# A change to a kernel

A Trainium2 kernel in raw Bass. Each change is traced through the code before it is run; then its result is given, and at the end why.

## The inputs

The reference program's inputs, by name, type and shape:

~~~text
L0_attn_x: float32 [4, 1024, 128]
L0_attn_qkv_w: float32 [128, 16, 192]
L0_attn_qkv_b: float32 [16, 192]
L0_attn_out_w: float32 [16, 64, 128]
L0_attn_out_b: float32 [128]
L0_ffn_w_gate: int32 [384, 128]
L0_ffn_w_up: int32 [384, 128]
L0_ffn_w_down: int32 [128, 384]
L1_attn_ln_w: float32 [128]
L1_attn_ln_b: float32 [128]
L1_attn_w_slow: float32 [128, 3088]
L1_attn_w_out: float32 [1024, 128]
L1_ffn_Wg: float32 [128, 8]
L1_ffn_W1: float32 [8, 128, 256]
L1_ffn_b1: float32 [8, 256]
L1_ffn_W2: float32 [8, 256, 128]
L1_ffn_b2: float32 [8, 128]
~~~

## The kernel

This version passes the check below. Parts that the changes do not touch are left out, as marked.

~~~python
from contextlib import ExitStack
import concourse.bass as bass
from concourse import mybir
F32 = mybir.dt.float32
F32R = mybir.dt.float32r
BF16 = mybir.dt.bfloat16
I32 = mybir.dt.int32
ALU = mybir.AluOpType
ACT = mybir.ActivationFunctionType
AX = mybir.AxisListType
P = 128
E = 128
B, S = 4, 1024
ROWS = S // P
H, D = 16, 64
PAIRS = H // 2
HID = 384
NHID = HID // P
X, XH, NXB = 8, 256, 2
TOP = 2
QG = 2
GB = ROWS // QG
# ... lines 23 to 27 left out
CREDIT = 1
SCORES = 2 * ROWS
FLIPS = GB + 2 * GB
def flips_before(qb):
    return qb if qb < GB else GB + 2 * (qb - GB)
def block_kernel(nc, x, qkv_w, qkv_b, out_w, out_b, w_gate, w_up, w_down, ln_w, ln_b, w_slow, w_out,
                 Wg, W1, b1, W2, b2, out):
    top = ExitStack()
    with top:
        def sem(name):
            return top.enter_context(nc.semaphore(name))
# ... lines 39 to 42 left out
        pair = [psum("pair0", [P, 1024]), psum("pair1", [P, 1024])]
# ... lines 44 to 46 left out
        x1 = sbuf("x1", [P, B, ROWS, E])
        ident = sbuf("ident", [P, P])
        columns = sbuf("columns", [P, COLUMNS])
        minus_half = sbuf("minus_half", [P, ROWS])
        eps = sbuf("eps", [P, ROWS])
        slow_sb = sbuf("slow_sb", [P, 3, H * D])
        beta_w = sbuf("beta_w", [P, H])
        wout_sb = sbuf("wout_sb", [P, PAIRS, E])
# ... lines 55 to 57 left out
        kept = pair, flip, accum, misc, x1, ident, columns, minus_half, eps
        late = slow_sb, beta_w, wout_sb, wg_sb, b2_sb, late_loaded
# ... lines 60 to 62 left out
def layer0(nc, sem, sbuf, kept, x, qkv_w, qkv_b, out_w, out_b, w_gate, w_up, w_down, ln_w, ln_b, w_slow, w_out, Wg, b1, b2, late):
    pair, flip, accum, misc, x1, ident, columns, minus_half, eps = kept
    slow_sb, beta_w, wout_sb, wg_sb, b2_sb, late_loaded = late
    bq8, bk = columns[:, 0:H], columns[:, H:2 * H]
    ctx = ExitStack()
    with ctx:
        def sb(name, shape, dt=F32):
            return sbuf(name, shape, dt, ctx)
# ... lines 71 to 75 left out
        outw_sb = sb("outw_sb", [P, PAIRS, E])
# ... lines 77 to 79 left out
        xn_all = sb("xn_all", [P, B, ROWS, E])
        xn = sb("xn", [P, ROWS, E])
        xnT = sb("xnT", [P, S])
        stats = sb("stats", [P, ROWS, 6])
        mv = sb("mv", [P, ROWS, 2])
        rstd = sb("rstd", [P, ROWS])
# ... lines 86 to 90 left out
        v_sb = sb("v_sb", [P, ROWS, 2 * D])
# ... lines 92 to 97 left out
        probs_T = sb("probs_T", [P, 2, ROWS, 512])
        att_T = sb("att_T", [P, PAIRS, S])
# ... lines 100 to 135 left out
        with nc.Block() as block:
            @block.sync
            def _(sp):
# ... lines 139 to 153 left out
                with sp.Fori(0, B) as b:
                    with sp.Fori(0, PAIRS) as n:
                        sp.wait_ge(v_made, b * PAIRS + n + CREDIT)
# ... lines 157 to 161 left out
            def _(pool):
# ... lines 163 to 186 left out
                pool.dma_start(wout_sb[:], w_out.rearrange("(n p) e -> p n e", p=P)).then_inc(late_loaded, 16)
                pool.dma_start(wg_sb[:], Wg).then_inc(late_loaded, 16)
                pool.dma_start(b2_sb[:], b2).then_inc(late_loaded, 16)
                with pool.Fori(0, B) as b:
# ... lines 191 to 193 left out
                    pool.tensor_tensor(xn[:], xn_all[:, bass.ds(b, 1), :, :].rearrange("p a r e -> p (a r) e"),
                                       zero[:].unsqueeze(1).broadcast_to([P, ROWS, E]), ALU.add).then_inc(xn_placed, 1)
                    pool.wait_ge(small_loaded, 32)
                    pool.tensor_tensor(x1[:, bass.ds(b, 1), :, :].rearrange("p a r e -> p (a r) e"),
                                       x1[:, bass.ds(b, 1), :, :].rearrange("p a r e -> p (a r) e"),
                                       outb_bc[:].unsqueeze(1).broadcast_to([P, ROWS, E]), ALU.add).then_inc(xob_ready, 1)
                    with pool.Fori(0, PAIRS) as n:
                        pool.wait_ge(pair_loaded, 80 * (b * PAIRS + n + 1))
# ... lines 202 to 205 left out
            def _(act):
# ... lines 207 to 209 left out
                def keep_part(it, n, h, c):
# ... lines 211 to 213 left out
                    act.activation((q_st, k_hi)[c][h][:], pair[h][:], ACT.Identity, bias=bias[:, bass.ds(2 * n + h, 1)]
                                   ).then_inc(hi_kept, 1)
                def softmax(it, qb, h):
                    i = 2 * qb + h
                    act.wait_ge(max_ready, it * SCORES + i + 1)
                    act.activation(probs[:, h, qb % 2, 0:P * (qb + 1)], pair[h][:, columns_of(qb)], ACT.Exp,
                                   bias=neg_max[:, i:i + 1], accum_out=row_sum[:, i:i + 1]).then_inc(probs_ready, 1)
                def keep_flip(it, qb, h):
# ... lines 222 to 225 left out
                    act.activation(probs_T[:, h, key0 + lo:key0 + qb + 1, at:at + P],
                                   flip[1][:, 0:P * (qb + 1 - lo)].rearrange("p (k q) -> p k q", q=P),
                                   ACT.Copy).then_inc(flip1_kept, 1)
                def keep_recip(it, g):
                    act.wait_ge(recip_flipped, it * QG + g + 1 + CREDIT)
                    act.wait_ge(att_kept, it * QG + g + CREDIT)
                    act.activation(recip_T[:], misc[:], ACT.Copy).then_inc(recipT_kept, 1)
# ... lines 233 to 236 left out
                def unit(it, n, more):
# ... lines 238 to 250 left out
                    for qb in range(5, ROWS - 1):
# ... lines 252 to 254 left out
                    for h in range(2):
                        if more:
                            keep_part(it + 1, n + 1, h, 0)
                        keep_flip(it, ROWS - 1, h)
# ... lines 259 to 264 left out
                with act.Fori(0, B) as b:
                    act.wait_ge(xn_flipped1, b + 1 + CREDIT)
                    act.activation(xnT[:, 512:1024], flip[1][:], ACT.Copy).then_inc(xnT_act, 1)
                    for c in range(2):
                        for h in range(2):
                            keep_part(b * PAIRS, 0, h, c)
                    for j in range(NHID):
                        act.wait_ge(gate_ready, b * NHID + j + 1)
                        act.wait_ge(hid_kept, b * NHID + j + CREDIT)
                        act.activation(act_gate[:], pair[0][:], ACT.Silu).then_inc(silu_ready, 1)
                    begin(b * PAIRS)
                    with act.Fori(0, PAIRS - 1) as n:
                        unit(b * PAIRS + n, n, True)
                    unit(b * PAIRS + PAIRS - 1, PAIRS - 1, False)
            @block.vector
            def _(dve):
# ... lines 281 to 286 left out
                with dve.Fori(0, B) as b:
                    dve.wait_ge(x_loaded, 16 * B)
                    rows = [x1[:, bass.ds(b, 1), r, :].rearrange("p a e -> p (a e)") for r in range(ROWS)]
                    for r in range(ROWS):
# ... lines 291 to 294 left out
                    for r in range(ROWS):
# ... lines 296 to 298 left out
                    for r in range(ROWS):
# ... lines 300 to 305 left out
                dve.tensor_copy(gate_T[:], pair[0][:, 0:HID]).then_inc(setup_copied, 1)
                dve.tensor_copy(up_T[:], pair[0][:, HID:2 * HID]).then_inc(setup_copied, 1)
                dve.tensor_copy(down_T[:], pair[1][:, 0:HID]).then_inc(setup_copied, 1)
                dve.tensor_copy(columns[:], pair[1][:, 512:512 + COLUMNS]).then_inc(setup_copied, 1)
# ... lines 310 to 313 left out
                def keep_rest(it, n, h, c):
# ... lines 315 to 317 left out
                    dve.scalar_tensor_tensor((q_st, k_lo)[c][h][rows, :], pair[h][rows, :], bias[rows, bass.ds(2 * n + h, 1)],
                                             (q_st, k_hi)[c][h][rows, :].bitcast(F32), ALU.add, ALU.subtract
                                             ).then_inc(lo_kept, 1)
                def maximum(it, qb, h):
                    i = 2 * qb + h
                    dve.wait_ge(scores_ready, it * SCORES + i + 1)
                    dve.tensor_reduce(out=neg_max[:, i:i + 1], in_=pair[h][:, columns_of(qb)], axis=AX.X,
# ... lines 325 to 352 left out
                def unit(it, n, more):
# ... lines 354 to 367 left out
                    for qb in range(5, ROWS - 1):
# ... lines 369 to 371 left out
                    for h in range(2):
                        if more:
                            keep_rest(it + 1, n + 1, h, 0)
                        keep_flip(it, ROWS - 1, h)
# ... lines 376 to 382 left out
                with dve.Fori(0, B) as b:
                    dve.wait_ge(xn_flipped0, b + 1)
                    dve.tensor_copy(xnT[:, 0:512], flip[0][:]).then_inc(xnT_dve, 1)
                    for c in range(2):
                        for h in range(2):
                            keep_rest(b * PAIRS, 0, h, c)
                    for j in range(NHID):
                        dve.wait_ge(silu_ready, b * NHID + j + 1)
                        dve.wait_ge(up_ready, b * NHID + j + 1)
                        dve.tensor_tensor(hid_T[:, j, :], pair[1][:], act_gate[:], ALU.mult).then_inc(hid_kept, 1)
                    begin(b * PAIRS, 0)
                    with dve.Fori(0, PAIRS - 1) as n:
                        unit(b * PAIRS + n, n, True)
                    unit(b * PAIRS + PAIRS - 1, PAIRS - 1, False)
# ... lines 397 to 402 left out
            def _(pe):
# ... lines 404 to 409 left out
                for w in range(2):
                    for j in range(NHID):
                        pe.transpose(pair[0][:, w * HID + j * P:w * HID + (j + 1) * P], raw_f[:, w, j * P:(j + 1) * P], ident[:])
                for j in range(NHID):
                    pe.transpose(pair[1][:, j * P:(j + 1) * P], raw_f[:, 2, j * P:(j + 1) * P], ident[:])
                pe.transpose(pair[1][:, 512:512 + COLUMNS], stage[:], ident[0:COLUMNS, 0:COLUMNS]).then_inc(setup_flipped, 1)
                pe.wait_ge(mask_made, 2)
                pe.wait_ge(setup_copied, 4)
                def project(it, h, c):
                    if c:
                        pe.wait_ge(lo_kept, 4 * it + h + 1)
                    for half in range(2):
                        last = pe.matmul(pair[h][:, 512 * half:512 * (half + 1)],
# ... lines 423 to 425 left out
                def project_values(it):
                    for r in range(ROWS):
# ... lines 428 to 430 left out
                def score(it, qb, h):
# ... lines 432 to 439 left out
                    for lo in range(0, L, 512):
                        w = max(2 * P, min(512, L - lo))
                        for k, part in enumerate((k_hi, k_lo)):
                            pe.matmul(pair[h][:, at + lo:at + lo + w], lhsT=q_st[h][:, P * qb:P * (qb + 1)],
                                      rhs=part[h][:, lo:lo + w], start=k == 0, stop=k == 1 and lo + 512 < L)
                    pe.matmul(pair[h][:, at + L - P:at + L], lhsT=ident_bf[:], rhs=mask[:], start=False, stop=True
                              ).then_inc(scores_ready, 1)
                def flip_probs(it, qb, h):
# ... lines 448 to 450 left out
                    for f, before, lo, hi in todo:
                        pe.wait_ge((flip0_kept, flip1_kept)[f], before)
# ... lines 453 to 463 left out
                def weigh(it, g):
                    done = it * FLIPS + flips_before(GB * (g + 1)) + CREDIT
                    pe.wait_ge(flip0_kept, done)
                    pe.wait_ge(flip1_kept, done)
# ... lines 468 to 480 left out
                def unit(it, more):
# ... lines 482 to 498 left out
                    for qb in range(5, ROWS - 1):
# ... lines 500 to 504 left out
                    for h in range(2):
                        if more:
                            pe.wait_ge(probs_ready, it * SCORES + 2 * (ROWS - 1) + h + 1 + CREDIT)
                            project(it + 1, h, 0)
                        flip_probs(it, ROWS - 1, h)
# ... lines 510 to 517 left out
                with pe.Fori(0, B) as b:
                    pe.wait_ge(xn_placed, b + 1)
                    pe.wait_ge(x1_kept, 2 * b + CREDIT)
                    for r in range(ROWS):
# ... lines 522 to 527 left out
                    pe.wait_ge(q_scaled, b * PAIRS + 1)
                    for c in range(2):
                        for h in range(2):
                            project(b * PAIRS, h, c)
                    for j in range(NHID):
                        for h, w_T in enumerate((gate_T, up_T)):
                            if j == 0:
                                pe.wait_ge(lo_kept, 4 * PAIRS * b + 2 + h + 1)
# ... lines 536 to 539 left out
                            for half in range(2):
                                last = pe.matmul(pair[h][:, 512 * half:512 * (half + 1)], lhsT=w_T[:, P * j:P * (j + 1)],
# ... lines 542 to 545 left out
                    begin(b * PAIRS)
                    with pe.Fori(0, PAIRS - 1) as n:
                        unit(b * PAIRS + n, True)
                    unit(b * PAIRS + PAIRS - 1, False)
                    pe.wait_ge(outw_loaded, 16)
                    pe.wait_ge(att_kept, (b + 1) * PAIRS * QG + CREDIT)
                    for r in range(ROWS):
                        dst = flip[r // GB][:, P * (r % GB):P * (r % GB + 1)]
                        for n2 in range(PAIRS):
                            pe.matmul(dst, lhsT=att_T[:, n2, P * r:P * (r + 1)], rhs=outw_sb[:, n2, :], start=n2 == 0, stop=False)
                        for j in range(NHID):
                            last = pe.matmul(dst, lhsT=hid_T[:, j, P * r:P * (r + 1)], rhs=down_T[:, P * j:P * (j + 1)],
                                             start=False, stop=j == NHID - 1)
                        if r % GB == GB - 1:
                            last.then_inc(branch_ready, 1)
def layer1(nc, sem, sbuf, kept, W1, W2, late, out):
    pair, flip, accum, misc, x1, ident, columns, minus_half, eps = kept
    slow_sb, beta_w, wout_sb, wg_sb, b2_sb, late_loaded = late
    b1_col, lnw_col, lnb_col = columns[:, 2 * H:2 * H + X * NXB], columns[:, COLUMNS - 2:COLUMNS - 1], columns[:, COLUMNS - 1:COLUMNS]
    HD = H * D
    PARTS = 3 * B
    XS = X // B
    PRODS = 2 * B - 1
    SUMS = B - 1
    STEPS = SUMS * (SUMS + 1) // 2 - SUMS
    HALVES = 2 * B
    ctx = ExitStack()
    with ctx:
        def sb(name, shape, dt=F32):
            return sbuf(name, shape, dt, ctx)
        w1_sb = sb("w1_sb", [P, X, XH])
        w2_sb = sb("w2_sb", [P, X, NXB, E])
        experts_loaded = sem("experts_loaded")
        stats1 = sb("stats1", [P, B, 6])
        mv_n, mv_h = sb("mv_n", [P, B, 2]), sb("mv_h", [P, B, 2])
        rstd_n, rstd_h = sb("rstd_n", [P, B]), sb("rstd_h", [P, B])
        nrm = sb("nrm", [P, B, E])
        hat = sb("hat", [P, B, E])
        nrm_T = sb("nrm_T", [P, B * P])
        h_T = sb("h_T", [P, B * P])
        small = sb("small", [P, B * (H + X)])
        sig = sb("sig", [P, 2, B * H])
        beta = sb("beta", [P, B, H])
        gate = sb("gate", [P, B, X])
        stat4 = sb("stat4", [P, 4, B])
        above = sb("above", [P, B, X, X])
        equal = sb("equal", [P, B, X, X])
        earlier = sb("earlier", [P, X, X])
        rank = sb("rank", [P, B, X])
        score = sb("score", [P, B, X])
        score_T = sb("score_T", [X, B * P])
        e_buf = sb("e_buf", [P, 2, HD])
# ... lines 598 to 603 stand in the diff
        kk = sb("kk", [P, B, H])
        qk = sb("qk", [P, B, H])
        U = sb("U", [P, B, B, H])
# ... lines 607 to 613 stand in the diff
        inv_step, varn_step = sem("inv_step"), sem("varn_step")
        varn_ready, rstdn_ready, varh_ready, rstdh_ready = sem("varn_ready"), sem("rstdn_ready"), sem("varh_ready"), sem("rstdh_ready")
        nrm_ready, hat_ready, resid_ready = sem("nrm_ready"), sem("hat_ready"), sem("resid_ready")
        nrm_flipped, hat_flipped, nrmT_kept, hT_kept = sem("nrm_flipped"), sem("hat_flipped"), sem("nrmT_kept"), sem("hT_kept")
        small_made, small_kept, beta_low, beta_exp = sem("small_made"), sem("small_kept"), sem("beta_low"), sem("beta_exp")
# ... lines 619 to 625 stand in the diff
        terms_ready, sum_step, sum_ready = sem("terms_ready"), sem("sum_step"), sem("sum_ready")
        out_flipped, outT_kept = sem("out_flipped"), sem("outT_kept")
        attn_ready, fin_ready, stored = sem("attn_ready"), sem("fin_ready"), sem("stored")
        out_v = out.rearrange("s (t p) e -> t p s e", p=P)
        def heads(ap):
            return ap.rearrange("p (h d) -> p h d", h=H)
        def rows_of(t):
            return x1[:, :, bass.ds(t, 1), :].rearrange("p s a e -> p s (a e)")
        def row_of(t, s):
            return x1[:, s, bass.ds(t, 1), :].rearrange("p a e -> p (a e)")
        def tiles(engine, body):
            body(0, True, False)
            with engine.Fori(1, ROWS - 1) as t:
                body(t, False, False)
            body(ROWS - 1, False, True)
        with nc.Block() as block:
            @block.sync
            def _(sp):
                sp.dma_start(w1_sb[:], W1.rearrange("x e h -> e x h")).then_inc(experts_loaded, 16)
                sp.dma_start(w2_sb[:], W2.rearrange("x (j p) e -> p x j e", p=P)).then_inc(experts_loaded, 16)
                with sp.Fori(0, ROWS) as t:
                    sp.wait_ge(fin_ready, t + 1)
                    sp.dma_start(out_v[t], rows_of(t)).then_inc(stored, 16)
                sp.wait_ge(stored, 16 * ROWS)
            @block.gpsimd
            def _(pool):
                pool.memset(earlier[:], 1.0).then_inc(earlier_step, 1)
                pool.wait_ge(earlier_step, 1)
                pool.affine_select(out=earlier[:], in_=earlier[:], compare_op=ALU.is_gt, fill=0.0, base=0,
                                   pattern=[[1, X], [-1, X]], channel_multiplier=0).then_inc(earlier_made, 1)
                def deviation(t, mv, rstd, ready, step, done):
                    pool.wait_ge(ready, t + 1)
                    pool.tensor_tensor(rstd[:], mv[:, :, 1], eps[:, 0:B], ALU.add).then_inc(varn_step, 1)
                    pool.wait_ge(varn_step, 2 * t + step)
                    pool.tensor_tensor(rstd[:], rstd[:], minus_half[:, 0:B], ALU.pow).then_inc(done, 1)
                def norm_deviation(t):
                    deviation(t, mv_n, rstd_n, varn_ready, 1, rstdn_ready)
                def hat_deviation(t):
# ... lines 664 to 668 left out
                def products(t, s, first):
                    dst = prod[s % 2]
                    pool.wait_ge(qk_kept, 2 * (B * t + s + 1))
                    if s >= 2 or not first:
                        pool.wait_ge(prod_used, B * t + s - 1)
                    if s:
                        pool.tensor_tensor(dst[:, 0:s, :], ks[:, 0:s, :],
                                           ks[:, s:s + 1, :].broadcast_to([P, s, HD]), ALU.mult).then_inc(prod_ready, 1)
                    pool.tensor_tensor(dst[:, s:2 * s + 1, :], ks[:, 0:s + 1, :],
                                       qs[:, s % 2:s % 2 + 1, :].broadcast_to([P, s + 1, HD]), ALU.mult).then_inc(prod_ready, 1)
# ... lines 679 to 694 left out
                    products(t, 1, first)
                    products(t, 2, first)
                    if not last:
                        hat_deviation(t + 1)
                    sums(t, 1)
                    products(t, 3, first)
                    if not last:
                        residual(t + 1)
                norm_deviation(0)
                hat_deviation(0)
                residual(0)
                tiles(pool, tile)
                sums(ROWS - 1, 2)
                sums(ROWS - 1, 3)
            @block.scalar
            def _(act):
                def begin(t):
                    act.wait_ge(nrm_flipped, t + 1)
                    act.activation(nrm_T[:], flip[0][:], ACT.Copy).then_inc(nrmT_kept, 1)
                    act.wait_ge(hat_flipped, t + 1)
                    act.activation(h_T[:], flip[1][:], ACT.Identity, bias=lnb_col, scale=lnw_col).then_inc(hT_kept, 1)
                    act.wait_ge(small_made, t + 1)
                    act.activation(small[:], flip[0][:, 0:B * (H + X)], ACT.Copy).then_inc(small_kept, 1)
                    act.wait_ge(small_kept, t + 1)
                    act.activation(sig[:, 0, :], small[:, 0:B * H], ACT.Relu, scale=-1.0).then_inc(beta_low, 1)
                    act.activation(sig[:, 1, :], small[:, 0:B * H], ACT.Abs).then_inc(beta_low, 1)
                    act.wait_ge(beta_low, 2 * t + 2)
                    act.activation(sig[:], sig[:], ACT.Exp, scale=-1.0).then_inc(beta_exp, 1)
                    act.wait_ge(logit_ready, t + 1)
                    act.activation(gate[:], gate[:], ACT.Exp).then_inc(gate_exp, 1)
                def exps(t, s, first):
                    for k in range(2):
                        act.wait_ge(part_ready, PARTS * t + 3 * s + k + 1)
                        if s or not first:
                            act.wait_ge(qk_kept, 2 * (B * t + s - 1) + k + 1)
                        act.activation(e_buf[:, k, :], pair[(3 * s + k) % 2][:], ACT.Relu, scale=-1.0).then_inc(low_ready, 1)
                        act.wait_ge(low_ready, 2 * (B * t + s) + k + 1)
# ... lines 732 to 740 stand in the diff
                        if e >= 2 or not first:
                            act.wait_ge(y_ready, X * t + e - 1)
                        act.activation(hid[:, e % 2, j, :], flip[j][:], ACT.Relu,
                                       bias=b1_col[:, NXB * e + j:NXB * e + j + 1]).then_inc(hid_kept, 1)
# ... lines 745 to 751 stand in the diff
                    if not first:
                        act.wait_ge(attn_ready, t)
                    act.activation(score_T[:], flip[1][0:X, :], ACT.Copy).then_inc(scoreT_kept, 1)
                def tile(t, first, last):
                    for s in range(B):
                        keep_values(t, s, first)
                        if s < B - 1:
                            exps(t, s + 1, first)
                        relus(t, XS * s + 1, first)
                        if s < B - 1:
                            relus(t, XS * (s + 1), first)
                        if s == 2:
                            keep_scores(t, first)
                        if s >= 2:
                            keep_out(t, s - 2)
                        elif not first:
                            keep_out(t - 1, s + 2)
                    if not last:
                        begin(t + 1)
                        exps(t + 1, 0, False)
                        relus(t + 1, 0, False)
                begin(0)
                exps(0, 0, True)
                relus(0, 0, True)
                tiles(act, tile)
                for r in range(2, B):
                    keep_out(ROWS - 1, r)
            @block.vector
# ... lines 780 to 792 stand in the diff
                        last = dve.bn_stats(stats1[:, s, :], src(s))
                    last.then_inc(norm_step, 1)
                    dve.wait_ge(norm_step, 2 * t + step)
                    dve.memset(eps[:, 0:B], EPS)
                    for s in range(B):
                        last = dve.bn_aggr(mv[:, s, :], stats1[:, s, :])
                    last.then_inc(ready, 1)
                def normalise(src, dst, mv, rstd, rstd_ready, done, t):
                    dve.wait_ge(rstd_ready, t + 1)
                    for s in range(B):
                        last = dve.tensor_scalar(dst[:, s, :], src(s), mv[:, s, 0:1], rstd[:, s:s + 1],
                                                 ALU.subtract, ALU.mult)
                    last.then_inc(done, 1)
                def norm_statistics(t):
                    statistics(lambda s: row_of(t, s), mv_n, 1, varn_ready, t)
                def norm(t):
                    normalise(lambda s: row_of(t, s), nrm, mv_n, rstd_n, rstdn_ready, nrm_ready, t)
                    dve.wait_ge(nrm_ready, t + 1)
                    statistics(lambda s: nrm[:, s, :], mv_h, 2, varh_ready, t)
# ... lines 812 to 818 stand in the diff
                    logits = small[:, B * H:B * (H + X)].rearrange("p (s x) -> p s x", s=B)
                    dve.wait_ge(small_kept, t + 1)
                    link(dve.tensor_reduce(out=mx, in_=logits, axis=AX.X, op=ALU.max))
                    dve.tensor_tensor(gate[:], logits, over(mx), ALU.subtract).then_inc(logit_ready, 1)
                    dve.wait_ge(beta_exp, t + 1)
                    link(dve.tensor_scalar(sig[:, 1, :], sig[:, 1, :], 1.0, None, ALU.add))
                    link(dve.reciprocal(sig[:, 1, :], sig[:, 1, :]))
                    link(dve.tensor_tensor(beta[:].rearrange("p s h -> p (s h)"), sig[:, 0, :], sig[:, 1, :], ALU.mult))
                    dve.wait_ge(gate_exp, t + 1)
                    link(dve.tensor_reduce(out=total, in_=gate[:], axis=AX.X, op=ALU.add))
                    link(dve.reciprocal(inv, total))
                    link(dve.tensor_tensor(gate[:], gate[:], over(inv), ALU.mult))
                    mine = gate[:].unsqueeze(3).broadcast_to([P, B, X, X])
                    other = gate[:].unsqueeze(2).broadcast_to([P, B, X, X])
                    dve.tensor_tensor(above[:], other, mine, ALU.is_gt)
                    link(dve.tensor_tensor(equal[:], other, mine, ALU.is_equal))
                    dve.wait_ge(earlier_made, 1)
                    link(dve.tensor_tensor(equal[:], equal[:], earlier[:].unsqueeze(1).broadcast_to([P, B, X, X]), ALU.mult))
                    link(dve.tensor_tensor(above[:], above[:], equal[:], ALU.add))
                    link(dve.tensor_reduce(out=rank[:], in_=above[:], axis=AX.X, op=ALU.add))
                    link(dve.scalar_tensor_tensor(rank[:], rank[:], float(TOP), gate[:], ALU.is_lt, ALU.mult))
                    link(dve.tensor_reduce(out=top_sum, in_=rank[:], axis=AX.X, op=ALU.add))
                    link(dve.reciprocal(inv, top_sum))
                    dve.tensor_tensor(score[:], rank[:], over(inv), ALU.mult).then_inc(score_ready, 1)
                    dve.wait_ge(score_ready, t + 1)
                def keep(t, s):
                    for k, dst in enumerate((qs[:, s % 2, :], ks[:, s, :])):
                        dve.wait_ge(e_ready, 2 * (B * t + s) + k + 1)
                        dve.scalar_tensor_tensor(dst, pair[(3 * s + k) % 2][:], 0.0, e_buf[:, k, :],
                                                 ALU.max, ALU.add).then_inc(qk_kept, 1)
                def invert(t, s):
                    base = 3 * (B * t + s)
                    dve.wait_ge(qk_kept, 2 * (B * t + s + 1))
                    dve.tensor_reduce(out=inv_qk[:, s, 0, :], in_=heads(qs[:, s % 2, :]), axis=AX.X, op=ALU.add)
                    dve.tensor_reduce(out=inv_qk[:, s, 1, :], in_=heads(ks[:, s, :]), axis=AX.X, op=ALU.add).then_inc(inv_step, 1)
                    dve.wait_ge(inv_step, base + 1)
                    dve.reciprocal(inv_qk[:, s, :, :], inv_qk[:, s, :, :]).then_inc(inv_step, 1)
                    dve.wait_ge(inv_step, base + 2)
                    dve.tensor_tensor(U[:, s, s, :], inv_qk[:, s, 1, :], beta[:, s, :], ALU.mult).then_inc(inv_step, 1)
                    dve.wait_ge(inv_step, base + 3)
                    dve.scalar_tensor_tensor(decay[:, s, :], inv_qk[:, s, 1, :], -1.0, U[:, s, s, :], ALU.mult, ALU.mult)
                def gather(t, e):
                    dve.wait_ge(y_ready, X * t + e + 1)
                    if e == 0:
                        dve.wait_ge(resid_ready, t + 1)
                    for s in range(B):
# ... lines 865 to 871 stand in the diff
                        dve.tensor_reduce(out=kk[:, 0:r, :], in_=src[:, 0:r, :].rearrange("p s (h d) -> p s h d", h=H),
# ... lines 873 to 878 stand in the diff
                                               kk[:, 0:r, :].unsqueeze(2).broadcast_to([P, r, r, H]), ALU.mult))
                        if r > 1:
                            link(dve.tensor_reduce(out=U[:, r, 0:r, :], in_=tmp[:, 0:r, 0:r, :].rearrange("p s u h -> p u h s"),
                                                   axis=AX.X, op=ALU.add))
                        link(dve.tensor_tensor(U[:, r, 0:r, :], U[:, r, 0:r, :] if r > 1 else tmp[:, 0, 0:1, :],
                                               decay[:, r:r + 1, :].broadcast_to([P, r, H]), ALU.mult))
                    n = r + 1
                    link(dve.tensor_tensor(tmp[:, 0:n, 0:n, :], U[:, 0:n, 0:n, :],
                                           qk[:, 0:n, :].unsqueeze(2).broadcast_to([P, n, n, H]), ALU.mult))
                    if r:
                        link(dve.tensor_reduce(out=M[:, 0:n, :], in_=tmp[:, 0:n, 0:n, :].rearrange("p s u h -> p u h s"),
                                               axis=AX.X, op=ALU.add))
                    link(dve.tensor_tensor(M[:, 0:n, :], M[:, 0:n, :] if r else tmp[:, 0, 0:1, :],
# ... lines 892 to 898 stand in the diff
                                      vs[:, 0:n, :].rearrange("p s (h d) -> p (s h) d", h=H),
                                      M[:, 0:n, :].rearrange("p s h -> p (s h)").unsqueeze(2).broadcast_to([P, n * H, D]),
                                      ALU.mult).then_inc(terms_ready, 1)
                def finish(t):
                    dve.wait_ge(y_kept, X * (t + 1))
                    dve.wait_ge(attn_ready, t + 1)
# ... lines 905 to 940 stand in the diff
            def _(pe):
                pe.wait_ge(late_loaded, 16 * 7)
                pe.wait_ge(experts_loaded, 32)
                def begin(t, very_first):
                    pe.wait_ge(nrm_ready, t + 1)
                    if not very_first:
                        pe.wait_ge(outT_kept, HALVES * (t - 1) + 3)
                    for s in range(B):
                        last = pe.transpose(flip[0][:, P * s:P * (s + 1)], nrm[:, s, :], ident[:])
                    last.then_inc(nrm_flipped, 1)
                    pe.wait_ge(hat_ready, t + 1)
                    if not very_first:
                        pe.wait_ge(outT_kept, HALVES * (t - 1) + 4)
                    for s in range(B):
                        last = pe.transpose(flip[1][:, P * s:P * (s + 1)], hat[:, s, :], ident[:])
                    last.then_inc(hat_flipped, 1)
                    pe.wait_ge(nrmT_kept, t + 1)
                    for s in range(B):
                        pe.matmul(flip[0][:, B * H + X * s:B * H + X * (s + 1)], lhsT=nrm_T[:, P * s:P * (s + 1)], rhs=wg_sb[:],
                                  start=True, stop=True)
                    pe.wait_ge(hT_kept, t + 1)
                    for s in range(B):
                        last = pe.matmul(flip[0][:, H * s:H * (s + 1)], lhsT=h_T[:, P * s:P * (s + 1)], rhs=beta_w[:],
                                         start=True, stop=True)
                    last.then_inc(small_made, 1)
                def project(t, s, c, first):
                    n = 3 * s + c
                    if c == 2:
                        pe.wait_ge(qk_kept, 2 * (B * t + s) + 1)
                    elif c == 1 and (s or not first):
                        pe.wait_ge(vs_kept, B * t + s)
                    elif c == 0 and (s or not first):
                        pe.wait_ge(qk_kept, 2 * (B * t + s))
                    for half in range(2):
                        last = pe.matmul(pair[n % 2][:, 512 * half:512 * (half + 1)], lhsT=h_T[:, P * s:P * (s + 1)],
                                         rhs=slow_sb[:, c, 512 * half:512 * (half + 1)], start=True, stop=True)
                    last.then_inc(part_ready, 1)
                def hidden(t, e, first):
                    for j in range(NXB):
                        if e == 0:
                            pe.wait_ge((small_kept, hT_kept)[j], t + 1)
                        elif e % XS and (e > 3 * XS or (e > XS and not first)):
                            pe.wait_ge(outT_kept, HALVES * t + 2 * (e // XS - 3) + j + 1)
# ... lines 984 to 986 left out
                                  stop=True).then_inc(hid_ready, 1)
                def expert(t, e, first):
                    pe.wait_ge(hid_kept, X * NXB * t + NXB * (e + 1))
                    if e or not first:
                        pe.wait_ge(y_kept, X * t + e)
                    for s in range(B):
                        for j in range(NXB):
                            last = pe.matmul(accum[:, P * s:P * (s + 1)], lhsT=hid[:, e % 2, j, P * s:P * (s + 1)],
                                             rhs=w2_sb[:, e, j, :], start=j == 0, stop=j == NXB - 1)
                    last.then_inc(y_ready, 1)
                def flip_scores(t):
                    pe.wait_ge(score_ready, t + 1)
                    pe.wait_ge(hid_kept, NXB * (X * t + 3 * XS + 1))
                    for s in range(B):
                        last = pe.transpose(flip[1][0:X, P * s:P * (s + 1)], score[:, s, :], ident[:])
                    last.then_inc(score_flipped, 1)
                def flip_out(t, r, now, slot):
                    if r:
                        pe.wait_ge(sum_ready, SUMS * t + r)
                    else:
                        pe.wait_ge(terms_ready, B * t + 1)
                    for j in range(2):
                        if now is None:
                            pe.wait_ge(outT_kept, HALVES * t + 2 * (r - 1) + j + 1)
                        elif r == 0 and j == 1:
                            pe.wait_ge(scoreT_kept, t + 1)
                        else:
                            pe.wait_ge(hid_kept, X * NXB * now + NXB * min(XS * (slot + 1), X - 1) + j + 1)
                        for n in range(PAIRS // 2):
                            at = P * (PAIRS // 2 * j + n)
                            last = pe.transpose(flip[j][:, P * n:P * (n + 1)], terms[r % 2][:, 0, at:at + P], ident[:])
                        last.then_inc(out_flipped, 1)
                def join(t, r, first):
                    if r == 0:
                        pe.wait_ge(scoreT_kept, t + 1)
                        if not first:
                            pe.wait_ge(fin_ready, t)
                    dst = misc[:, P * r:P * (r + 1)]
# ... lines 1025 to 1031 stand in the diff
                    for c in range(2):
                        project(t, 0, c, first)
                    hidden(t, 0, first)
                def tile(t, first, last):
                    for s in range(B):
                        project(t, s, 2, first)
                        if s < B - 1:
                            for c in range(2):
                                project(t, s + 1, c, first)
                        hidden(t, XS * s + 1, first)
                        expert(t, XS * s, first)
                        if s < B - 1:
                            hidden(t, XS * (s + 1), first)
                        if s == 2:
                            flip_scores(t)
                        if s >= 2:
                            flip_out(t, s - 2, t, s)
                        elif not first:
                            flip_out(t - 1, s + 2, t, s)
                        expert(t, XS * s + 1, first)
                        if s >= 2:
                            join(t, s - 2, first)
                        elif not first:
                            join(t - 1, s + 2, False)
                    if not last:
                        begin(t + 1, False)
                        start(t + 1, False)
                begin(0, True)
                start(0, True)
                tiles(pe, tile)
                for r in range(2, B):
                    flip_out(ROWS - 1, r, None, None)
                    join(ROWS - 1, r, False)
_INS = ['L0_attn_x', 'L0_attn_qkv_w', 'L0_attn_qkv_b', 'L0_attn_out_w', 'L0_attn_out_b', 'L0_ffn_w_gate', 'L0_ffn_w_up',
        'L0_ffn_w_down', 'L1_attn_ln_w', 'L1_attn_ln_b', 'L1_attn_w_slow', 'L1_attn_w_out', 'L1_ffn_Wg', 'L1_ffn_W1',
        'L1_ffn_b1', 'L1_ffn_W2', 'L1_ffn_b2']
def kernel(**inputs):
    import numpy as np
# ... lines 1070 to 1081 left out
~~~

## The check

Each version is built for the chip and then run in the instruction-level simulator with its race detector on. The run must end, and the outputs must be finite and agree with the reference within bounds. A version can fail by a data race, a semaphore race, a deadlock, NaN or inf, wrong values, a read of memory that it has not written, or a refusal by the build. The simulator fills memory that was never written with NaN and refuses most reads of bytes that still belong to an earlier tile.

## Change 1, to the kernel above

~~~diff
--- before.py
+++ after.py
@@ -598,6 +598,7 @@
         qs = sb("qs", [P, 2, HD])
         ks = sb("ks", [P, B, HD])
         vs = sb("vs", [P, B, HD])
+        v_next = sb("v_next", [P, HD])
         inv_qk = sb("inv_qk", [P, B, 2, H])
         decay = sb("decay", [P, B, H])
         prod = [sb("prod0", [P, 2 * B - 3, HD]), sb("prod1", [P, 2 * B - 1, HD])]
@@ -607,7 +608,7 @@
         tmp = sb("tmp", [P, B, B, H])
         M = sb("M", [P, B, H])
         terms = [sb("terms0", [P, B - 1, HD]), sb("terms1", [P, B, HD])]
-        outs_T = sb("outs_T", [P, 2, PAIRS, P])
+        outs_T = sb("outs_T", [P, PAIRS, P])
         hid = sb("hid", [P, 2, NXB, B * P])
         earlier_step, earlier_made = sem("earlier_step"), sem("earlier_made")
         u_cleared, norm_step, gate_step, row_step = sem("u_cleared"), sem("norm_step"), sem("gate_step"), sem("row_step")
@@ -619,7 +620,7 @@
         logit_ready, gate_exp = sem("logit_ready"), sem("gate_exp_l1")
         score_ready, score_flipped, scoreT_kept = sem("score_ready"), sem("score_flipped"), sem("scoreT_kept")
         part_ready, low_ready, e_ready = sem("part_ready"), sem("low_ready"), sem("e_ready")
-        qk_kept, vs_kept = sem("qk_kept"), sem("vs_kept")
+        qk_kept, vs_kept, v0_placed = sem("qk_kept"), sem("vs_kept"), sem("v0_placed")
         hid_ready, hid_kept = sem("hid_ready"), sem("hid_kept_l1")
         y_ready, y_kept = sem("y_ready"), sem("y_kept")
         prod_ready, prod_used = sem("prod_ready"), sem("prod_used")
@@ -732,9 +733,12 @@
                         act.activation(e_buf[:, k, :], e_buf[:, k, :], ACT.Exp, scale=-1.0).then_inc(e_ready, 1)
                 def keep_values(t, s, first):
                     act.wait_ge(part_ready, PARTS * t + 3 * s + 3)
-                    if not first:
+                    if s == 1 and not first:
                         act.wait_ge(terms_ready, B * t)
-                    act.activation(vs[:, s, :], pair[(3 * s + 2) % 2][:], ACT.Copy).then_inc(vs_kept, 1)
+                    act.activation(vs[:, s, :] if s else v_next[:], pair[(3 * s + 2) % 2][:], ACT.Copy).then_inc(vs_kept, 1)
+                    if s == 1:
+                        act.wait_ge(vs_kept, B * t + 1)
+                        act.activation(vs[:, 0, :], v_next[:], ACT.Copy).then_inc(v0_placed, 1)
                 def relus(t, e, first):
                     for j in range(NXB):
                         act.wait_ge(hid_ready, X * NXB * t + NXB * e + j + 1)
@@ -745,7 +749,7 @@
                 def keep_out(t, r):
                     for j in range(2):
                         act.wait_ge(out_flipped, HALVES * t + 2 * r + j + 1)
-                        act.activation(outs_T[:, r % 2, PAIRS // 2 * j:PAIRS // 2 * (j + 1), :].rearrange("p n q -> p (n q)"),
+                        act.activation(outs_T[:, PAIRS // 2 * j:PAIRS // 2 * (j + 1), :].rearrange("p n q -> p (n q)"),
                                        flip[j][:], ACT.Copy).then_inc(outT_kept, 1)
                 def keep_scores(t, first):
                     act.wait_ge(score_flipped, t + 1)
@@ -780,13 +784,13 @@
             def _(dve):
                 dve.memset(U[:], 0.0).then_inc(u_cleared, 1)
                 dve.wait_ge(u_cleared, 1)
-                def links(done, total, t):
+                def links(done, steps, t, total, before):
                     count = [0]
                     def link(op):
                         op.then_inc(done, 1)
                         count[0] += 1
-                        assert count[0] <= total
-                        dve.wait_ge(done, total * t + count[0])
+                        assert count[0] <= steps
+                        dve.wait_ge(done, total * t + before + count[0])
                     return link
                 def statistics(src, mv, step, ready, t):
                     for s in range(B):
@@ -812,7 +816,7 @@
                 def norm_of_norm(t):
                     normalise(lambda s: nrm[:, s, :], hat, mv_h, rstd_h, rstdh_ready, hat_ready, t)
                 def gates(t):
-                    link = links(gate_step, GATES, t)
+                    link = links(gate_step, GATES, t, GATES, 0)
                     mx, total, top_sum, inv = (stat4[:, k, :] for k in range(4))
                     def over(ap):
                         return ap.unsqueeze(2).broadcast_to([P, B, X])
@@ -865,7 +869,7 @@
                         last = dve.scalar_tensor_tensor(row_of(t, s), accum[:, P * s:P * (s + 1)], score[:, s, e:e + 1],
                                                         row_of(t, s), ALU.mult, ALU.add)
                     last.then_inc(y_kept, 1)
-                def mixing(t, r, link):
+                def sum_products(t, r):
                     src = prod[r % 2]
                     dve.wait_ge(prod_ready, PRODS * t + 2 * r + 1)
                     if r:
@@ -873,6 +877,8 @@
                                           axis=AX.X, op=ALU.add)
                     dve.tensor_reduce(out=qk[:, 0:r + 1, :], in_=src[:, r:2 * r + 1, :].rearrange("p s (h d) -> p s h d", h=H),
                                       axis=AX.X, op=ALU.add).then_inc(prod_used, 1)
+                def mixing(t, r):
+                    link = links(row_step, LINKS[r], t, sum(LINKS), sum(LINKS[:r]))
                     dve.wait_ge(prod_used, B * t + r + 1)
                     if r:
                         link(dve.tensor_tensor(tmp[:, 0:r, 0:r, :], U[:, 0:r, 0:r, :],
@@ -892,7 +898,8 @@
                                            inv_qk[:, r, 0:1, :].broadcast_to([P, n, H]), ALU.mult))
                 def row(t, r, first):
                     n = r + 1
-                    dve.wait_ge(vs_kept, B * t + n)
+                    dve.wait_ge(v0_placed, t + 1)
+                    dve.wait_ge(vs_kept, B * t + max(n, 2))
                     if r >= 2 or not first:
                         dve.wait_ge(out_flipped, HALVES * t + 2 * (r - 1))
                     dve.tensor_tensor(terms[r % 2][:, 0:n, :].rearrange("p s (h d) -> p (s h) d", h=H),
@@ -905,36 +912,42 @@
                     dve.tensor_tensor(rows_of(t), misc[:].rearrange("p (s e) -> p s e", s=B), rows_of(t), ALU.add
                                       ).then_inc(fin_ready, 1)
                 def tile(t, first, last):
-                    link = links(row_step, ROW_LINKS, t)
                     for s in range(B):
                         keep(t, s)
-                        if s == 0 and not first:
-                            row(t - 1, B - 1, False)
                         if s:
                             gather(t, XS * s - 1)
+                        if s == 0 and not first:
+                            sum_products(t - 1, B - 1)
+                            gather(t, 0)
+                            mixing(t - 1, B - 1)
+                            row(t - 1, B - 1, False)
                         if s == 2 and not first:
                             finish(t - 1)
                         if s == 3 and not last:
                             norm_of_norm(t + 1)
                         invert(t, s)
-                        if s == 0 and not last:
+                        if s == 1 and not last:
                             norm_statistics(t + 1)
-                        gather(t, XS * s)
+                        if s:
+                            sum_products(t, s - 1)
+                        if s or first:
+                            gather(t, XS * s)
                         if s == 2 and not last:
                             norm(t + 1)
                         if s:
-                            mixing(t, s - 1, link)
+                            mixing(t, s - 1)
                             row(t, s - 1, first)
                     gather(t, X - 1)
                     if not last:
                         gates(t + 1)
-                    mixing(t, B - 1, link)
-                GATES, ROW_LINKS = 14, 19
+                GATES, LINKS = 14, (2, 5, 6, 6)
                 norm_statistics(0)
                 norm(0)
                 norm_of_norm(0)
                 gates(0)
                 tiles(dve, tile)
+                sum_products(ROWS - 1, B - 1)
+                mixing(ROWS - 1, B - 1)
                 row(ROWS - 1, B - 1, False)
                 finish(ROWS - 1)
             @block.tensor
@@ -1025,7 +1038,7 @@
                     pe.matmul(dst, lhsT=score_T[:, P * r:P * (r + 1)], rhs=b2_sb[:], start=True, stop=False)
                     pe.wait_ge(outT_kept, HALVES * t + 2 * (r + 1))
                     for n in range(PAIRS):
-                        last = pe.matmul(dst, lhsT=outs_T[:, r % 2, n, :], rhs=wout_sb[:, n, :], start=False, stop=n == PAIRS - 1)
+                        last = pe.matmul(dst, lhsT=outs_T[:, n, :], rhs=wout_sb[:, n, :], start=False, stop=n == PAIRS - 1)
                     if r == B - 1:
                         last.then_inc(attn_ready, 1)
                 def start(t, first):
~~~

### Trace

1. Hunks in order.
   - New SBUF tile `v_next` [P, HD].
   - `outs_T` loses its `r % 2` half.
   - New semaphore `v0_placed`.
   - ACT `keep_values` sends s = 0 to `v_next`, moves its `terms_ready` wait to s = 1, and copies `v_next` into `vs[:, 0, :]` there.
   - `keep_out` and `join` use the single `outs_T`.
   - DVE `links` takes an explicit base.
   - `mixing` splits into `sum_products` (prod0/prod1, `kk`, `qk`, `prod_ready`, `prod_used`) and the linked part.
   - `row` waits on `v0_placed` and `max(n, 2)`.
   - DVE `tile` moves row 3's summing and mixing into the next tile, and `norm_statistics` to s = 1.
   - The tail adds `sum_products` and `mixing` for the last row.

2. Space. `v_next` costs 1024·4 = 4096 bytes per partition. `outs_T` shrinks from 2·8·128·4 = 8192 to 4096. The net is zero.

3. Does the single `outs_T` let ACT overwrite what `join` still reads? `keep_out(t, r)` waits `out_flipped, HALVES * t + 2 * r + j + 1`. PE issues `join(t, r-1)` before `flip_out(t, r)` in every slot, and in the tail loop as well. The Trainium skill's TensorE page says that matmuls start and complete in program order, so the increment from the transposes of r follows the join's last read of r-1. In the other direction, `join` waits `outT_kept, HALVES * t + 2 * (r + 1)`. This closes.

4. `v_next`: who writes it before the copy reads it? `keep_values(t, 0)` increments `vs_kept` to 4t+1, and the copy has `act.wait_ge(vs_kept, B * t + 1)` in front of it. Can tile t+1 overwrite `v_next` while the copy of tile t reads it? DVE `row(t, 0)` waits `v0_placed, t + 1` and raises `terms_ready`. PE `flip_out(t, 0)` waits for that, and ACT's `keep_out(t, 0)` waits for its flips. That precedes `keep_values(t+1, 0)` on ACT, so a semaphore chain orders them.

5. `vs[:, 0, :]` and `vs[:, 1, :]` are overwritten at s = 1, after `terms_ready, B * t`, which is `row(t-1, 3)`. Rows of tile t wait for `v0_placed` t+1 and at least 4t+2 of `vs_kept`. For r = 0 that covers both ACT writes, and for r = 3 it asks 4t+4. This is sound.

6. Does the moved wait block? ACT at s = 1 of tile t needs `row(t-1, 3)`, which DVE issues at s = 0. That row needs `prod_ready` 7t, raised by pool after `products(t-1, 3)`, which itself needs only `qk_kept` 8t and an old `prod_used`. It also needs `out_flipped` 8(t-1)+4, from `flip_out(t-1, 1)` inside PE's tile t-1. The new `gather(t, 0)` in front needs `expert(t, 0)`. PE reaches that expert after `project(t, 1, 0)` on `qk_kept` 8t+2, given by `keep(t, 0)`, and after `project(t, 1, 1)` on `vs_kept` 4t+1. `keep_values(t, 0)` gives the latter without waiting for terms. No cycle shows among these lines; part of pool's tile is left out.

7. Link counts. r = 0 makes two links (tmp, M). r = 1 makes tmp, U, tmp, M's reduce and M, which is five. r = 2 and r = 3 add U's reduce, which makes six. `LINKS = (2, 5, 6, 6)` sums to 19, and the bases are 0, 2, 7, 13. For t = 1, r = 3 the last wait is 19+13+6 = 38. The counts agree, and `LINKS` is bound before `tiles` runs.

8. `prod` buffers. `products(t, s)` waits `prod_used, B * t + s - 1`. For s = 1 that is 4t, which is `sum_products(t-1, 3)`, so prod1 is safe. For s = 0 it is 4t-1, `sum_products(t-1, 2)`, which is right for prod0.

9. The delayed summing also delays the wait `dve.wait_ge(prod_ready, PRODS * t + 2 * r + 1)`. What else did that wait guard? Before the change, `mixing(t, B - 1, link)` ended the DVE tile, so `prod_ready` reached 7t+7 before `keep(t+1, 0)`. After it, DVE's order is `gather(t, 7)`, `gates(t+1)`, `keep(t+1, 0)`, and only then `sum_products(t, 3)`.
   `keep` writes `qs[:, s % 2, :], ks[:, s, :]`, so at s = 0 it writes `qs[:, 0]` and `ks[:, 0]`. Pool's `products(t, 3)` reads `ks[:, 0:3]` and `ks[:, 3:4]` in its first instruction, and `ks[:, 0:4]` with `qs[:, 1]` in its second. Both read `ks[:, 0, :]`. `qs[:, 0]` is not shared here, since `products(t, 2)` was already awaited by `sum_products(t, 2)`.

10. Does any other chain carry `products(t, 3)` to `keep(t+1, 0)`?
   - `keep(t+1, 0)` waits only `e_ready` 8(t+1)+1 and +2. Those come from ACT `exps(t+1, 0)`, which waits `part_ready`, `qk_kept` and `low_ready`.
   - PE's `project(t+1, 0, c)` waits `vs_kept` and `qk_kept`. `begin(t+1)` waits `nrm_ready`, `hat_ready`, `outT_kept`, `nrmT_kept` and `hT_kept`.
   - Behind `hat_ready` is `rstdh_ready`, from pool's `hat_deviation(t + 1)`. The printed pool tile puts that before `sums(t, 1)` and `products(t, 3, first)`.
   - PE's `flip_out(t, 1)` waits `sum_ready` for r = 1, raised by `sums(t, 1)`, also before `products(t, 3)`.
   - After `products(t, 3)` pool has `residual(t + 1)`. The printed wait on `resid_ready` is in `gather(t, e)` for e = 0, and `gather(t+1, 0)` comes after `keep(t+1, 0)`.
   - `prod_ready` is waited for only in `sum_products`.
   - In the other direction, `products(t, 3)` waits `qk_kept` 8t+8, which is `keep(t, 3)`, and nothing of tile t+1.
   So no path orders pool's reads and DVE's write of `ks[:, 0, :]`. With t = 0, `products(0, 3)` waits `qk_kept` 8, while `keep(1, 0)` waits `e_ready` 9 and 10. Neither wait shows the other access complete.

11. Remaining places. `qs[:, 1]` is next written by `keep(t+1, 1)`, after `sum_products(t, 3)` has waited 7t+7, so only `ks[:, 0]` is exposed. `invert(t, 0)` writes `inv_qk`, `decay` and `U` at index 0 after `row(t-1, 3)`, behind the linked reads of `mixing`. `gates(t+1)` rewrites `beta` and `score` before `mixing(t, 3)`, which reads `decay` and `inv_qk` instead, and after `gather(t, 7)`. `norm_statistics` at s = 1 writes `eps` after the previous deviations were awaited through `rstdh_ready`.

12. Weighing. `v_next`, the single `outs_T` and the link counts hold. The lost ordering between pool's `products(t, 3)` and DVE's `keep(t+1, 0)` on `ks[:, 0, :]` stands at every tile boundary, first at t = 0 to 1. Stale or mixed products could follow from it, but the unordered pair exists on any schedule and should be met first. The forecast is a data race.

Verdict before the run: it fails with a data race (chance of passing: 6 in 100).

### Result

The version failed with a data race.

~~~text
RaceCondition: Single-core race (core 0)
WRITE(ks) without proper synchronization with prior op READ(ks) which is Pool instruction #89, but this WRITE is only synchronized with Pool instructions through #88.
Prior Instruction I-2095 :  PL TensorTensor wait:S[prod_used]>=2 out=[dt.float32@prod1_set:[[7168, 128], [1, 3072]]] in=[dt.float32@ks_set:[[4096, 128], [1, 3072]], dt.float32@ks_set+3072:[[4096, 128], [0, 3], [1, 1024]]] op=AluOpType.mult  update:S[prod_ready]++1
Current Instruction I-3072 : DVE TensorScalarPtr wait:S[e_ready]>=R[DVE_tmp_3069] out=[dt.float32@ks_set:[[4096, 128], [1, 1024]]] in=[dt.float32@pair1_set:[[1024, 128], [1, 1024]], 0, dt.float32@e_buf_set+1024:[[2048, 128], [1, 1024]]] op0=AluOpType.max reverse0=False op1=AluOpType.add reverse1=False apply_transpose=False is_tensor_scalar_addr=False is_scalar_tensor_tensor=True is_tensor_tensor_scan=False negate_second_output=False  update:S[qk_kept]++1
~~~

## Trying a fix

Steps 9 and 10 of the trace found this fault. I-2095 is the first instruction of pool's `products(t, 3)`, reading `ks[:, 0:3]` into `prod1` behind `prod_used` 2. I-3072 is the write of `ks[:, 0]` in `keep(t+1, 0)`, covered only through Pool instruction #88, one short of the reader #89.

~~~diff
--- before.py
+++ after.py
@@ -914,4 +914,6 @@
                 def tile(t, first, last):
                     for s in range(B):
+                        if s == 0 and not first:
+                            dve.wait_ge(prod_ready, PRODS * t)
                         keep(t, s)
                         if s:
~~~

A tile raises `prod_ready` 1+2+2+2 = 7 times, so `PRODS * t` before `keep(t, 0)` covers both products of row 3. Those need only `qk_kept` 8t and an older `prod_used`, both given earlier, so no cycle appears; the summing and mixing stay delayed. Pool's next increment needs `keep(t, 0)`, hence follows the wait. Space is unchanged. What remains is a second fault behind the first, in `vs`, `outs_T` or left-out pool lines; the recount shows none. Chance of passing: 90 in 100.

The patched version passed the check.

The run confirms that the wait on `prod_ready` orders the two accesses and closes no cycle in the simulator; the patched version was not run on a chip. The patch cures the fault but adds more order than needed: it also holds the `qs[:, 0]` write, giving up that overlap, where a wait before the k = 1 write would do. In the forecast, "need only" is too narrow: `products(t, 3)` also queues behind `sums(t, 1)`, partly left out.

## Why change 1 failed

The rule comes from the message: a write must be synchronized with the earlier read of the same bytes. Before the change `mixing(t, B - 1, link)` ended the DVE tile, and its wait on `prod_ready` held the next tile's `keep` behind Pool's last reads of `ks`.

A chip is exposed too: the Trainium skill's architecture page says that engines synchronize only through semaphores. An early write would feed next-tile keys into the products; not run.

The trace in hindsight. The forecast was right. Steps 9 and 10 decided it; the message confirms the row, the reader and the writer, and the pass of the patched version bears out the wait that moved. Step 10's placing of the `sum_ready` and `rstdh_ready` increments rests on left-out Pool lines, without saying so; the message's Pool limit agrees with it.

Step 12 has one false word, "Stale" in "Stale or mixed products". The write is the later access, so an early one would give keys of tile t+1, newer than intended. Step 6's "needs only" is too narrow: `products(t-1, 3)` also queues on Pool behind `hat_deviation(t)` and `sums(t-1, 1)`, whose bodies are left out. Step 6 also passes over the wait for `resid_ready` t+1 in `gather(t, 0)`. The recounted numbers hold: 7t+7, 38, 8(t-1)+4, `e_ready` 9 and 10, `qk_kept` 8. The pass of the patched version, which differs from the failing one in that wait alone, also settles step 6's doubt about a cycle and supports steps 3 to 5 in the simulator.

To carry over. When a consumer's wait is moved later on its queue, list every write that now runs before it and check whether that wait was also what held those writes behind the producer's reads of its inputs.
